# A change to a kernel

A Trainium2 kernel in Tile. Each change is traced through the code before it is run; then its result is given, and at the end why.

## The kernel

This version passes the check below. Parts that the changes do not touch are left out, as marked.

~~~python
import math
from contextlib import ExitStack
from functools import partial
import numpy as np
import concourse.bass as bass
import concourse.tile as tile
from concourse import mybir
from concourse.masks import make_identity
from concourse._compat import with_exitstack
F32 = mybir.dt.float32
BF16 = mybir.dt.bfloat16
I32 = mybir.dt.int32
# ... lines 13 to 17 left out
P = 128
# ... lines 19 to 21 left out
E = 8
CAP = 256
NCH = CAP // 128
DH = 256
H1 = 8
FF = 512
NFC = FF // P
FEW = 512
NFEW = FEW // P
# ... lines 31 to 57 left out
):
    nc = tc.nc
    B, S, D = h.shape
    N = B * S
    NT = N // P
    NBLK = NT // 4
    assert S == 2 * P and D == P
    x_dram = h.rearrange("b s d -> (b s) d").rearrange("(t p) d -> p t d", p=P)
    o_dram = out.rearrange("b s d -> (b s) d").rearrange("(t p) d -> p t d", p=P)
    const = ctx.enter_context(tc.tile_pool(name="const", bufs=1))
    xpool = ctx.enter_context(tc.tile_pool(name="xpool", bufs=1))
    w1pool = ctx.enter_context(tc.tile_pool(name="w1pool", bufs=1))
    dram = ctx.enter_context(tc.tile_pool(name="dram", bufs=1, space=DRAM))
    def bc(ap, shape):
        return ap.to_broadcast(list(shape))
# ... lines 73 to 78 left out
    ident = const.tile([P, P], F32)
# ... lines 80 to 84 left out
    before = const.tile([P, P], F32)
# ... lines 86 to 106 left out
    slots = const.tile([P, FEW], F32)
    nc.gpsimd.iota(slots, pattern=[[1, FEW]], base=0, channel_multiplier=0, allow_small_or_imprecise_dtypes=True)
# ... lines 109 to 119 left out
    carry = const.tile([P, E, NT], F32)
    nc.vector.memset(carry, 1.0)
    nc.vector.memset(carry[:, :, 0:1], 0.0)
    WR = D + E
    xtab = dram.tile([N + FEW, WR], F32)
    ytab = dram.tile([N + CAP, D], F32)
    acc = dram.tile([N + FEW, D], F32)
    big = ctx.enter_context(tc.tile_pool(name="big", bufs=1))
    wk = ctx.enter_context(tc.tile_pool(name="wk", bufs=2))
    ps = ctx.enter_context(tc.tile_pool(name="ps", bufs=8, space=PSUM))
    def bank(shape, name="sc"):
        return ps.tile(shape, F32, tag="sc", name=name)
    chain = {"on": False}
    class InOrder:
        def __init__(self, engine):
            self.engine = engine
            self.last = None
        def __getattr__(self, name):
            f = getattr(self.engine, name)
            def issue(*args, **kw):
                ins = f(*args, **kw)
                if chain["on"] and self.last is not None:
                    tc.add_manual_dep(
                        ins.ins,
                        self.last.name,
# ... lines 145 to 147 left out
                self.last = ins.ins if chain["on"] else None
                return ins
            return issue
    pe, dve, act, pool, sp = (InOrder(e) for e in (nc.tensor, nc.vector, nc.scalar, nc.gpsimd, nc.sync))
    def matmul(*args, **kw):
        return pe.matmul(*args, **kw)
    def transpose(*args):
        return pe.transpose(*args)
    def tt(o, a, b, op, eng=None):
        (eng or dve).tensor_tensor(o, a, b, op)
    xnw = big.tile([P, NT, WR], F32, tag="xnw")
    xnT = big.tile([P, N], F32)
    def ln_stats(mv, t, k):
        st = wk.tile([P, 6], F32, tag="lnst", bufs=4, name="st")
        dve.bn_stats(st, x[:, t, :])
        dve.bn_aggr(mv[:, k, :], st)
    def rsqrt_of(o, var):
# ... lines 165 to 168 left out
        pool.tensor_scalar(o.bitcast(I32), v.bitcast(I32), -0.5, 1597463007.0, ALU.mult, ALU.add)
        for _ in range(3):
            tt(z, o, o, ALU.mult, pool)
            tt(z, z, v, ALU.mult, pool)
            pool.tensor_scalar(z, z, -0.5, 1.5, ALU.mult, ALU.add)
            tt(o, o, z, ALU.mult, pool)
    def normalize(o, t, mv, rstd, k):
        dve.tensor_scalar(o, x[:, t, :], mv[:, k, 0:1], rstd[:, k : k + 1], ALU.subtract, ALU.mult)
    mv0 = big.tile([P, NT, 2], F32)
    rstd0 = big.tile([P, NT], F32)
    def transpose0(i):
        pT = bank([P, 4, P], "pT")
        for k in range(4):
            transpose(pT[:, k, :], xnw[:, 4 * i + k, 0:D], ident)
        act.copy(xnT[:, 512 * i : 512 * i + 512], pT.rearrange("p k n -> p (k n)"))
    def inverse0(i):
        ts = slice(4 * i, 4 * i + 4)
        rsqrt_of(rstd0[:, ts], mv0[:, ts, 1])
    def normalize0(i, ks):
        for t in range(4 * i + ks[0], 4 * i + ks[-1] + 1):
            normalize(xnw[:, t, 0:D], t, mv0, rstd0, t)
# ... lines 190 to 192 left out
    dve.tensor_reduce(r32, ident.rearrange("p (j r) -> p r j", j=4), AX.X, ALU.add)
# ... lines 194 to 196 left out
    dve.tensor_scalar(qm, km, 1.0 / math.sqrt(D), None, ALU.mult)
    kone = r32[:, 16:17]
    spread = w1pool.tile([H0, H0, 8], F32)
    dve.tensor_copy(spread, bc(ident[0:H0, 0:H0].unsqueeze(2), [H0, H0, 8]))
# ... lines 201 to 207 left out
    for n, c0 in ((0, 0), (1, 2 * D)):
# ... lines 209 to 212 left out
            )
    wo_sb = w1pool.tile([P, D], F32)
    for s in range(2):
        for a in range(2):
            for j in range(4):
                r, hd = 64 * s + 32 * a + 8 * j, 8 * (8 * s + 2 * j + a)
                sp.dma_start(wo_sb[r : r + 8, :], Wo[hd : hd + 8, :])
    rw_sb = w1pool.tile([E, D], F32)
    sp.dma_start(rw_sb, router_w)
    rb_sb = w1pool.tile([P, E], F32)
    sp.dma_start(rb_sb, router_b.partition_broadcast(P))
    zeros = big.tile([P, NFEW, WR], F32)
# ... lines 225 to 231 stand in the diff
    def loads0():
        for e in range(0, E, 4):
            es = slice(e, e + 4)
            for k, src in ((0, W), (1, V)):
                for c in range(2):
                    e2 = slice(e + 2 * c, e + 2 * c + 2)
                    sp.dma_start(WV_sb[:, k, e2], src[e2].rearrange("e d f -> d e f"))
                    yield
            for c in range(2):
                e2 = slice(e + 2 * c, e + 2 * c + 2)
                sp.dma_start(Wout_sb[:, e2], W_out[e2].rearrange("e (c p) d -> p e c d", p=P))
                yield
# ... lines 244 to 247 left out
    for i, wsrc in enumerate((Wq, Wk, Wv)):
        sp.dma_start(wst[:, i, :], wsrc.rearrange("h d e -> (h d) e"))
    rW1_sb = w1pool.tile([P, D], F32)
    sp.dma_start(rW1_sb, rW1)
    rW2_sb = w1pool.tile([P, D], F32)
    sp.dma_start(rW2_sb, rW2)
    gnw_sb = w1pool.tile([P, 1], F32)
    sp.dma_start(gnw_sb, gn_w.unsqueeze(1))
    gnb_sb = w1pool.tile([P, 1], F32)
    sp.dma_start(gnb_sb, gn_b.unsqueeze(1))
    wr_sb = w1pool.tile([P, E], F32)
    sp.dma_start(wr_sb, Wr)
    br_sb = w1pool.tile([P, E], F32)
    sp.dma_start(br_sb, br.partition_broadcast(P))
    b1_sb = w1pool.tile([E * NFC, P], F32)
    sp.dma_start(b1_sb, fb1.rearrange("e (c p) -> (e c) p", p=P))
    b2_sb = w1pool.tile([E, D], F32)
    sp.dma_start(b2_sb, fb2)
# ... lines 266 to 268 left out
    def project(n):
        cols = slice(S * n, S * n + S)
        kU = wk.tile([P, 2, S], F32, tag="kU", name="kU")
        qM = wk.tile([P, 2, 2, S], F32, tag="qM", name="qM")
        pq = bank([P, 2, S], "pq")
        pk = bank([P, 2, S], "pk")
        for m, o in ((0, pq), (1, pk)):
            for s in range(2):
                matmul(o[:, s, :], lhsT=wqk[:, m, s, :], rhs=xnT[:, cols], start=True, stop=True)
        for a in range(2):
            act.activation(qM[:, :, a, :], pq, AF.Copy, scale=qm[:, a : a + 1])
        dve.tensor_scalar(kU, pk, kone, None, ALU.add)
        return kU, qM, vas[n % 3]
    def project_v(n):
        pv = bank([P, 2, P], "pv")
        for t in range(2):
            matmul(
                pv[:, t, :],
                lhsT=xnT[:, S * n + t * P : S * n + t * P + P],
                rhs=wqvk_sb[:, D : 2 * D],
# ... lines 289 to 293 left out
    def top(ops, u, js, nm):
        kU, qM, _ = ops
        banks = {j: bank([P, 512], "top") for j in js}
        todo = {j: [] for j in js}
        for j in js:
            r = slice(32 * j, 32 * j + 32)
            if u == 0:
                matmul(banks[j], lhsT=ident_bf, rhs=cmask.rearrange("p j k -> p (j k)"), start=True, stop=True)
                out = banks[j].rearrange("p (s a k) -> p s a k", s=2, a=2)
                for s in range(2):
                    for a in range(2):
                        todo[j].append((out[:, s, a], qM[r, s, a, 0:P], kU[r, s, 0:P], False, P))
            else:
# ... lines 307 to 309 left out
                for a in range(2):
                    todo[j].append((out[:, a], qM[r, s, a, P:S], kU[r, s, :], False, S))
        def after():
            for j in js:
                if u == 0:
                    o = nm[:, 0].rearrange("p (h j) -> p h j", j=4)[:, :, j]
                    i = banks[j].rearrange("p (a k) -> p a k", k=P)
                else:
                    o = nm[:, 1].rearrange("p (h j) -> p h j", j=4)[:, 2 * u - 2 : 2 * u, j]
                    i = banks[j].rearrange("p (a k) -> p a k", a=2)
                dve.tensor_reduce(o, i, AX.X, ALU.max, negate=True)
        return todo, after
    def top_rows(ops, nm):
        qM = ops[1]
        pm = bank([16, S], "pm")
        for c in range(2):
            transpose(pm[:, c * P : c * P + P], nm[:, c, :], ident)
        mT = wk.tile([16, S], F32, tag="mT", name="mT")
        dve.tensor_copy(mT, pm)
        for s in range(2):
            for a in range(2):
                h0 = 8 * s + 4 * a
                sp.dma_start(qM[16:P:32, s, a, :], mT[h0 : h0 + 4, :])
    def weights(ops, u, js, pts):
        kU, qM, _ = ops
        if u not in pts:
            pts[u] = wk.tile([P, 4, 512], F32, tag="pt1" if u == 0 else "pt0", bufs=1 if u == 0 else 2, name="pt")
        pt = pts[u]
        banks = {j: bank([P, 512], "wts") for j in js}
        todo = {j: [] for j in js}
# ... lines 340 to 348 left out
        def after():
            for j in js:
                act.activation(pt[:, j, :], banks[j], AF.Exp)
            diag = pt[:, js[0] : js[0] + 2, :]
            if u == 0:
                diag, m = diag.rearrange("p j (a q) -> p (j a) q", q=P), 8
            else:
                diag, m = diag.rearrange("p j (a q) -> p (j a) q", q=S)[:, :, 0:P], 4
            return pool.affine_select(
                out=diag,
                in_=diag,
                compare_op=ALU.is_ge,
                fill=0.0,
                base=0,
                pattern=[[0, m], [1, P]],
                channel_multiplier=-1,
            )
        return todo, after
    def together(*parts):
        todo = {}
        for t, _ in parts:
# ... lines 370 to 377 left out
    def values(ops, s, pts, num, dd):
# ... lines 379 to 396 left out
        sv = wk.tile([P, 2, S], F32, tag="sv", name="sv")
        act.copy(sv, av)
        sp.dma_start(dd[8 * s : 8 * s + 8, :].rearrange("(a j) q -> j a q", a=2), sv[2:P:32, :, :])
        for a in range(2):
            r = slice(64 * s + 32 * a, 64 * s + 32 * a + 32)
            sp.dma_start(num[r, :], sv[a:P:4, a, :])
    def denominators(dd):
        dc = wk.tile([P, 32], F32, tag="dc", name="dc")
        sp.dma_start(dc, dd.rearrange("r (c q) -> (r c) q", q=32))
        yield
        yield
        dr = wk.tile([P, 32], F32, tag="dr", name="dr")
        dve.reciprocal(dr, dc)
        di = dram.tile([H0, S], F32, tag="di", bufs=3, name="di")
        sp.dma_start(di.rearrange("r (c q) -> (r c) q", q=32), dr)
        yield
        yield
        den = wk.tile([H0, S], F32, tag="den", name="den")
        sp.dma_start(den, di)
        held["den"] = den
        yield
    def divide(num, den):
        pd = bank([P, S], "pd")
        matmul(pd, lhsT=spread.rearrange("r g d -> r (g d)"), rhs=den, start=True, stop=True)
        wv = wk.tile([P, S], F32, tag="wv", name="wv")
        tt(wv, num, pd, ALU.mult)
        return wv
    def project_out(n, wv):
        po = bank([P, 2, P], "po")
        for c in range(2):
            matmul(po[:, c, :], lhsT=wv[:, c * P : c * P + P], rhs=wo_sb, start=True, stop=True)
        t = 2 * n
        tt(x[:, t : t + 2, :], po, x[:, t : t + 2, :], ALU.add)
    idx = big.tile([P, E, NCH], I32)
    idx1 = big.tile([P, E, NFEW], I32)
    def pairwise(v, tie, nt, tags):
        vj = bc(v.unsqueeze(2), [P, nt, E, E])
        vi = bc(v.unsqueeze(3), [P, nt, E, E])
# ... lines 435 to 437 left out
        tt(g, vj, vi, ALU.is_gt)
        tt(q4, vj, vi, ALU.is_equal)
        tt(q, q, bc(tie.rearrange("p i j -> p (i j)").unsqueeze(1), [P, nt, E * E]), ALU.mult)
# ... lines 441 to 443 left out
    dve.tensor_scalar(rev, eid, -1.0, float(E), ALU.mult, ALU.add)
    lg = wk.tile([P, NT, E], F32, tag="xn1", bufs=1, name="lg")
    rwT = w1pool.tile([P, E], F32)
    def logits(i):
        plog = bank([P, 4, E], "plog")
        for k in range(4):
            t = 4 * i + k
            matmul(plog[:, k, :], lhsT=xnT[:, t * P : t * P + P], rhs=rwT, start=True, stop=True)
        tt(lg[:, 4 * i : 4 * i + 4, :], plog, bc(rb_sb.unsqueeze(1), [P, 4, E]), ALU.add)
    def load_router():
        prw = bank([P, 512], "prw")
        transpose(prw[:, 0:E], rw_sb, ident[0:E, 0:E])
        dve.tensor_copy(rwT, prw[:, 0:E])
    def choose():
        ra = wk.tile([P, 4, NT, E], F32, tag="qTm", name="ra")
        pick = ra[:, 0:2]
        eq, rest = ra[:, 2], ra[:, 3]
        val = wk.tile([P, 2, NT], F32, tag="rt", bufs=3, name="val")
        src = lg
        for k in range(2):
            dve.tensor_reduce(val[:, k, :], src, AX.X, ALU.max)
            tt(eq, src, bc(val[:, k, :].unsqueeze(2), [P, NT, E]), ALU.is_equal)
            tt(eq, eq, bc(rev.unsqueeze(1), [P, NT, E]), ALU.mult)
            yield
            at_ = wk.tile([P, NT], F32, tag="rt", bufs=3, name="at_")
            dve.tensor_reduce(at_, eq, AX.X, ALU.max)
            tt(pick[:, k], eq, bc(at_.unsqueeze(2), [P, NT, E]), ALU.is_equal)
            if k == 0:
                dve.scalar_tensor_tensor(rest, pick[:, 0], -3.0e38, lg, ALU.mult, ALU.add)
                src = rest
            yield
        asg = wk.tile([P, E, NT], F32, tag="qs", name="asg")
        tt(asg.rearrange("p e t -> p t e"), pick[:, 0], pick[:, 1], ALU.add)
        ed = wk.tile([P, NT], F32, tag="rt", bufs=3, name="ed")
        tt(ed, val[:, 1, :], val[:, 0, :], ALU.subtract)
        act.activation(ed, ed, AF.Exp)
        yield
        w0 = wk.tile([P, NT], F32, tag="rt", bufs=3, name="w0")
        dve.tensor_scalar(w0, ed, 1.0, None, ALU.add)
        dve.reciprocal(w0, w0)
        tt(ed, ed, w0, ALU.mult)
        for k, w in ((0, w0), (1, ed)):
            tt(pick[:, k], pick[:, k], bc(w.unsqueeze(2), [P, NT, E]), ALU.mult)
        yield
        tt(xnw[:, :, D : D + E], pick[:, 0], pick[:, 1], ALU.add)
        table = xtab[0:N, :].rearrange("(t p) d -> p t d", p=P)
        find = search(asg, NCH)
        for q in range(8):
            ts = slice(4 * q, 4 * q + 4)
# ... lines 493 to 499 stand in the diff
        matmul(pcnt[:, 1, :], lhsT=ones, rhs=asg_f, start=True, stop=True)
        tot = wk.tile([P, E * NT], F32, tag="qs", name="tot")
        dve.tensor_copy(tot, pcnt[:, 1, :])
        come = wk.tile([P, E * NT], F32, tag="sq", name="come")
        tt(come, pcnt[:, 0, :], asg_f, ALU.add)
        run = wk.tile([P, E, NT], F32, tag="s", name="run")
        run_f = run.rearrange("p e t -> p (e t)")
        dve.tensor_tensor_scan(run_f, carry.rearrange("p e t -> p (e t)"), tot, 0.0, ALU.mult, ALU.add)
        yield
        tt(tot, run_f, tot, ALU.subtract, pool)
        tt(come, come, tot, ALU.add, pool)
        slot_no = bc(slotc[:, 0:nch].unsqueeze(1), [P, E, nch])
        void = wk.tile([P, E, nch], F32, tag="void", bufs=1, name="void")
        tt(void, slot_no, bc(run[:, :, NT - 1 : NT], [P, E, nch]), ALU.is_ge)
        row = wk.tile([P, nch], F32, tag="row", bufs=1, name="row")
        dve.tensor_scalar(row, slotc[:, 0:nch], float(N - (P - 1)), None, ALU.add)
        tt(void, void, bc(row.unsqueeze(1), [P, E, nch]), ALU.mult)
        held["run"] = run
        yield
        yield
        pcT = bank([P, 512], "pcT")
        for h in range(2):
            transpose(pcT[:, h * P : h * P + P], come[:, h * P : h * P + P], ident)
            matmul(
                pcT[:, 2 * P + h : 2 * P + h + 1],
                lhsT=tot[0:1, h * P : h * P + P],
                rhs=ones[0:1, 0:1],
                start=True,
                stop=True,
                skip_group_check=True,
            )
        by = wk.tile([P, 2, P], F32, tag="sq", name="by")
        dve.tensor_copy(by, pcT[:, 0 : 2 * P].rearrange("p (h k) -> p h k", h=2))
        lim = wk.tile([P, 4], F32, tag="lim", bufs=1, name="lim")
        dve.tensor_copy(lim[:, 0:2], pcT[:, 2 * P : 2 * P + 2])
        tag, slot = "kT" if nch == NCH else "qTm", slots[:, 0 : nch * P]
        within = wk.tile([P, 2, nch * P], F32, tag=tag, name="within")
# ... lines 537 to 545 stand in the diff
        held["search"] = within, by, void
        yield
        yield
    def search_expert(e, nch=NCH, idx=idx):
        within, by, void = held["search"]
        pw = bank([P, nch, P], "pw")
        r = slice(32 * (e % 4), 32 * (e % 4) + 32)
        for c in range(nch):
            matmul(
                pw[:, c, :],
                lhsT=within[r, e // 4, c * P : c * P + P],
                rhs=by[r, e // 4, :],
                start=True,
                stop=True,
            )
        leq = wk.tile([P, nch, P - 1], BF16, tag="gp" if nch > NCH else "pw_g", bufs=1 if nch > NCH else 2, name="leq")
        tt(leq, pw[:, :, 0 : P - 1], bc(slotc[:, 0:nch].unsqueeze(2), [P, nch, P - 1]), ALU.is_le)
        o = wk.tile([P, nch], F32, tag="slot", name="slot")
        dve.tensor_reduce(o, leq, AX.X, ALU.add)
        tt(o, o, pw[:, :, P - 1], ALU.add)
        tt(o, o, void[:, e, :], ALU.add, pool)
# ... lines 567 to 572 stand in the diff
        xk = held["xk"][:, e % 3]
        for c in range(NCH):
            pool.indirect_dma_start(
                out=xk[:, c, :],
                out_offset=None,
                in_=xtab,
                in_offset=bass.IndirectOffsetOnAxis(ap=idx[:, e, c : c + 1], axis=0),
            )
        held[e] = [xk]
    def expert_a(e):
        xk = held[e][0]
        pxs = bank([P, CAP], "pxs")
        for c in range(NCH):
            transpose(pxs[:, c * P : c * P + P], xk[:, c, 0:D], ident)
        xsT = wk.tile([P, CAP], F32, tag="sq", name="xsT")
        act.copy(xsT, pxs)
        held[e] = [xk, xsT]
    def expert_b(e):
        xsT = held[e].pop()
        pb = bank([P, 2, CAP], "pb")
        pa = bank([P, 2, CAP], "pa")
# ... lines 594 to 597 left out
        act.activation(sb, pb, AF.Tanh, scale=0.5)
        hT = wk.tile([P, 2, CAP], F32, tag="s", name="ehT")
        dve.scalar_tensor_tensor(sb, sb, 1.0, pb, ALU.add, ALU.mult)
        dve.scalar_tensor_tensor(hT, sb, 0.5, pa, ALU.mult, ALU.mult)
        held[e].append(hT)
    def expert_c(e):
        xk, hT = held.pop(e)
        py = bank([P, 2, D], "py")
        for c in range(2):
            for f in range(2):
                matmul(
                    py[:, c, :],
                    lhsT=hT[:, f, c * P : c * P + P],
                    rhs=Wout_sb[:, e, f, :],
# ... lines 612 to 614 left out
        ys = wk.tile([P, 2, D], F32, tag="rg", name="ys")
        for c in range(2):
            act.activation(ys[:, c, :], py[:, c, :], AF.Copy, scale=xk[:, c, D + e : D + e + 1])
        held[e] = ys
    def scatter(e, c):
        pool.indirect_dma_start(
            out=ytab,
            out_offset=bass.IndirectOffsetOnAxis(ap=idx[:, e, c : c + 1], axis=0),
            in_=held[e][:, c, :],
            in_offset=None,
            compute_op=ALU.add,
        )
    def experts():
        steps = [search_expert, gather, None, expert_a, expert_b, expert_c]
        steps += [partial(scatter, c=c) for c in range(NCH)]
        for portion in range(2 * E + len(steps) - 2):
            for k in reversed(range(len(steps))):
                e, odd = divmod(portion - k, 2)
# ... lines 633 to 635 left out
    def combine(i):
        pool.dma_start(
            out=x[:, 4 * i : 4 * i + 4, :],
            in_=ytab[512 * i : 512 * i + 512, :].rearrange("(t p) d -> p t d", p=P),
            accum_op=ALU.add,
        )
        yield
    lin = np.linspace(np.log(1.0 / 512.0), np.log(1.0 / 32.0), H1)
# ... lines 644 to 647 left out
    kdec = w1pool.tile([P, H1], F32)
    wqk1 = w1pool.tile([P, 2, H1, 16], F32)
    wtok = w1pool.tile([P, 2 * D + E], F32)
    avg = w1pool.tile([P, H1], F32)
    b1T = w1pool.tile([P, E * NFC], F32)
    vms = [w1pool.tile([P, 2, 4, 4, 16], F32, name=f"vm{k}") for k in range(3)]
    prob = big.tile([P, NT, E], F32)
    gate = big.tile([P, NT, E], F32)
    retd = [dram.tile([P, 512], F32, name=f"retd{i}") for i in range(NBLK)]
    gstd = [dram.tile([H1, 512], F32, name=f"gstd{i}") for i in range(NBLK)]
    def prepare1():
        lrow = w1pool.tile([P, H1], F32)
        for hd in range(H1):
            pool.memset(lrow[:, hd : hd + 1], lng[hd])
# ... lines 662 to 666 left out
        act.activation(kdec, lrow, AF.Exp, scale=back)
        lmine = w1pool.tile([P, H1], F32)
        tt(lmine, lrow, blk16, ALU.mult)
        lcol = w1pool.tile([P, 2], F32)
        dve.tensor_reduce(lcol[:, 0:1], lmine, AX.X, ALU.add)
        dve.tensor_scalar(lcol[:, 1:2], lcol[:, 0:1], -1.0, None, ALU.mult)
        yield
        act.activation(qpow, ahead, AF.Exp, scale=lcol[:, 0:1])
        act.activation(kpow, ahead, AF.Exp, scale=lcol[:, 1:2])
        vmean = w1pool.tile([P, 1], F32)
        dve.tensor_reduce(vmean, wst[:, 2, :], AX.X, ALU.add)
        dve.tensor_scalar(vmean, vmean, 1.0 / 16.0, None, ALU.mult)
# ... lines 679 to 704 left out
    def transpose1(i, xn1):
        pT = bank([P, 4, P], "pT")
# ... lines 707 to 709 left out
    def retention_in(i):
        cols = slice(512 * i, 512 * i + 512)
        pq = bank([P, 512], "pq1")
        matmul(pq, lhsT=wqk1[:, 0].rearrange("p h e -> p (h e)"), rhs=xnT[:, cols], start=True, stop=True)
        qTm = wk.tile([P, 2, 512], F32, tag="qTm", name="qTm")
# ... lines 715 to 721 left out
    def scores1(n, ops1, s, gs):
        qTm, kT = ops1
# ... lines 724 to 732 left out
        pool.affine_select(
# ... lines 734 to 736 left out
            fill=0.0,
# ... lines 738 to 768 left out
    def retained(n, ops1, s, tok, rg):
        qTm, _ = ops1
        vm, st = tok
        pret = bank([P, S], "pret")
        for t in range(2):
            for a in range(2):
                for j in range(4):
                    matmul(
# ... lines 777 to 781 left out
                        skip_group_check=True,
                    )
        c = slice((n % 2) * S + P, (n % 2) * S + S)
        for a in range(2):
            matmul(
                pret[:, P:S],
                lhsT=st.rearrange("p h d -> p (h d)"),
                rhs=qTm[:, a, c],
                start=False,
                stop=True,
                skip_group_check=True,
            )
        half = rg[:, (n % 2) * S : (n % 2) * S + S]
        tt(
            half.rearrange("p (c n) -> p c n", c=2),
            pret.rearrange("p (c n) -> p c n", c=2),
            bc(qpow.unsqueeze(1), [P, 2, P]),
            ALU.mult,
# ... lines 800 to 803 left out
    def variance(n, sq, pvar):
        matmul(pvar[:, (n % 2) * S : (n % 2) * S + S], lhsT=avg, rhs=sq, start=True, stop=True)
    def group_std(i, rg, pvar):
        sp.dma_start(retd[i], rg)
        v8 = wk.tile([H1, 512], F32, tag="v8", bufs=1, name="v8")
        act.copy(v8, pvar)
        dv = dram.tile([H1, 512], F32, tag="dv", bufs=2, name="dv")
        sp.dma_start(dv, v8)
        yield
        yield
        vc = wk.tile([P, 32], F32, tag="vc", name="vc")
        sp.dma_start(vc, dv.rearrange("r (c q) -> (r c) q", q=32))
        yield
        yield
        vr = wk.tile([P, 32], F32, tag="vr", name="vr")
        rsqrt_of(vr, vc)
        sp.dma_start(gstd[i].rearrange("r (c q) -> (r c) q", q=32), vr)
        yield
    def gates(i):
        p = prob[:, 4 * i : 4 * i + 4, :]
        red = wk.tile([P, 4], F32, tag="red", name="red")
        dve.tensor_reduce(red, p, AX.X, ALU.max)
        tt(p, p, bc(red.unsqueeze(2), [P, 4, E]), ALU.subtract)
        act.activation(p, p, AF.Exp)
        yield
        dve.tensor_reduce(red, p, AX.X, ALU.add)
        dve.reciprocal(red, red)
        tt(p, p, bc(red.unsqueeze(2), [P, 4, E]), ALU.mult)
        g = pairwise(p, lower_eq, 4, ("pw_g", "pw_q"))
        yield
        cnt = wk.tile([P, 4, E], F32, tag="cnt", name="cnt")
        gp = wk.tile([P, 4, E, E], F32, tag="gp", bufs=1, name="gp")
        tt(gp, g, bc(p.unsqueeze(2), [P, 4, E, E]), ALU.mult, pool)
        dve.tensor_reduce(cnt, g, AX.X, ALU.add)
        dve.tensor_scalar(cnt, cnt, 1.5, None, ALU.is_lt)
        yield
        cum = wk.tile([P, 4, E], F32, tag="cum", name="cum")
        dve.tensor_reduce(cum, gp, AX.X, ALU.add)
        dve.tensor_scalar(cum, cum, TOP_P, None, ALU.is_lt)
        tt(cum, cum, cnt, ALU.max)
        tt(gate[:, 4 * i : 4 * i + 4, :], p, cum, ALU.mult)
        rows = xtab[512 * i : 512 * i + 512, :].rearrange("(t p) d -> p t d", p=P)
        sp.dma_start(rows[:, :, D:WR], gate[:, 4 * i : 4 * i + 4, :])
        yield
    def layer1(i):
# ... lines 849 to 857 left out
        xn1 = wk.tile([P, 4, D], F32, tag="xn1", bufs=1, name="xn1")
# ... lines 859 to 861 left out
        rows = xtab[512 * i : 512 * i + 512, :].rearrange("(t p) d -> p t d", p=P)
        sp.dma_start(rows[:, :, 0:D], xn1)
# ... lines 864 to 867 left out
        rg = wk.tile([P, 512], F32, tag="rg", name="rg")
# ... lines 869 to 877 left out
        tok1 = tokens(2 * i + 1)
        scores1(2 * i + 1, ops1, s1, (0, 1))
        yield
        tok1 = state(tok1)
        scores1(2 * i + 1, ops1, s1, (2, 3))
        yield
        sq0 = retained(2 * i, ops1, s0, tok0, rg)
        yield
        pvar = bank([H1, 512], "pvar")
        sq1 = retained(2 * i + 1, ops1, s1, tok1, rg)
        yield
# ... lines 889 to 895 stand in the diff
        done.add(i)
    def norms0():
        for i in range(2, NBLK + 4):
            for half in range(2):
                if i < NBLK:
                    for t in (4 * i + 2 * half, 4 * i + 2 * half + 1):
                        ln_stats(mv0, t, t)
                    if half == 1:
                        inverse0(i)
                if 2 <= i - 2 < NBLK:
                    normalize0(i - 2, (2 * half, 2 * half + 1))
                if half == 0 and 2 <= i - 3 < NBLK:
                    transpose0(i - 3)
                if half == 1 and 2 <= i - 3 < NBLK:
# ... lines 910 to 915 left out
    def load1():
        for q in range(E):
            sp.dma_start(fW1_sb[:, q, :], fW1[q])
            yield
            sp.dma_start(fW2_sb[:, q, :, :], fW2[q].rearrange("(c p) d -> p c d", p=P))
            yield
            zero(acc, q)
            yield
    NF = 8
    def after(portion, *gens):
        return [portion, [g for g in gens]]
    beside = [after(0, loads0()), after(0, norms0(), choose(), experts()), after(22, prepare1())]
# ... lines 928 to 934 stand in the diff
                try:
                    next(gens[0])
                    break
# ... lines 938 to 943 stand in the diff
        ops[n] = project(n)
        project_v(n)
    maxima[0] = wk.tile([P, 2, 16], F32, tag="nm", name="nm")
    for u in range(3):
        together(top(ops[0], u, (0, 1), maxima[0]), top(ops[0], u, (2, 3), maxima[0]))
    top_rows(ops[0], maxima[0])
    chain["on"] = True
    prev = None
    fW1_sb = fW2_sb = None
    for n in range(B):
        pts = {}
        num = wk.tile([P, S], F32, tag="num", name="num")
        dd = dram.tile([H0, S], F32, tag="dd", bufs=3, name="dd")
        if n + 1 < B:
            maxima[n + 1] = wk.tile([P, 2, 16], F32, tag="nm", name="nm")
        sums = denominators(prev[1]) if prev is not None else iter(())
        for u in range(3):
            for js, others in (((0, 1), (2, 3)), ((2, 3), (0, 1))):
                parts = [weights(ops[n], u, others, pts)]
                if n + 1 < B:
                    parts.insert(0, top(ops[n + 1], u, js, maxima[n + 1]))
                together(*parts)
# ... lines 966 to 972 stand in the diff
            top_rows(ops[n + 1], maxima[n + 1])
        if n + 2 < B:
            project_v(n + 2)
        values(ops[n], 0, pts, num, dd)
        if prev is not None:
            wv = divide(prev[0], held["den"])
        values(ops[n], 1, pts, num, dd)
        fill()
        if prev is not None:
            project_out(n - 1, wv)
        prev = num, dd
        fill()
        if n == 8:
# ... lines 986 to 1128 stand in the diff
                for i in range(NBLK):
                    add_gathered(i)
            for i in range(NBLK):
                dense(i, e)
# ... lines 1133 to 1145 stand in the diff
    "L0_attn_Wo",
    "L0_ffn_router_w",
    "L0_ffn_router_b",
    "L0_ffn_W",
    "L0_ffn_V",
    "L0_ffn_W_out",
    "L1_attn_Wq",
    "L1_attn_Wk",
    "L1_attn_Wv",
    "L1_attn_W1",
    "L1_attn_W2",
    "L1_attn_gn_w",
# ... lines 1158 to 1166 left out
def kernel(**inputs):
    import concourse.bacc as _bacc
    from concourse.bass_utils import run_bass_kernel_spmd as _run
    nc = _bacc.Bacc("TRN2", target_bir_lowering=False, num_devices=1)
    arrays, args = {}, []
    for name in _INS:
        a = np.ascontiguousarray(inputs[name])
        arrays[f"in_{name}_dram"] = a
        args.append(
            nc.dram_tensor(f"in_{name}_dram", a.shape, mybir.dt.from_np(a.dtype), kind="ExternalInput").ap()
        )
    for i, (shape, dtype) in enumerate(_OUTS):
        dt = mybir.dt.from_np(np.dtype(dtype))
        args.append(nc.dram_tensor(f"out_{i}_dram", shape, dt, kind="ExternalOutput").ap())
# ... lines 1181 to 1185 left out
~~~

## The check

Each version is built for the chip and then run in the instruction-level simulator with its race detector on. The run must end, and the outputs must be finite and agree with the reference within bounds. A version can fail by a data race, a semaphore race, a deadlock, NaN or inf, wrong values, a read of memory that it has not written, or a refusal by the build. The simulator fills memory that was never written with NaN and refuses most reads of bytes that still belong to an earlier tile. Tile gives a tile its slot at its first write; tiles of one tag take their slots in the order in which the code first writes them, while other ready work may be reordered; a deadlock over slots is found when the kernel is built.

## Change 1, to the kernel above

~~~diff
--- before.py
+++ after.py
@@ -225,7 +225,7 @@
     pool.memset(zeros, 0.0)
     sp.dma_start(xtab[N : N + FEW, :].rearrange("(p r) d -> p r d", p=P), zeros)
     WV_sb = big.tile([P, 2, E, DH], F32, tag="WV")
-    Wout_sb = big.tile([P, E, DH // P, D], F32)
+    Wout_sb = big.tile([P, E, DH // P, D], F32, tag="Wout")
     def zero(table, q):
         part = table[q * N // 8 : (q + 1) * N // 8, :].rearrange("(p r) d -> p r d", p=P)
         sp.dma_start(part, zeros[:, :, 0:D])
@@ -493,7 +493,7 @@
             sp.dma_start(table[:, ts, :], xnw[:, ts, :])
             next(find, None)
             yield
-    def search(asg, nch):
+    def search(asg, nch, both=False):
         pcnt = bank([P, 2, E * NT], "pcnt")
         asg_f = asg.rearrange("p e t -> p (e t)")
         matmul(pcnt[:, 0, :], lhsT=before, rhs=asg_f, start=True, stop=True)
@@ -537,9 +537,10 @@
         pool.tensor_copy(lim[:, 2:4], by[:, :, P - 1])
         past = wk.tile([P, 2, nch * P], F32, tag=tag, name="past")
         for h in range(2):
-            pool.tensor_scalar(within[:, h, :], slot, lim[:, h : h + 1], None, ALU.is_ge)
-            pool.tensor_scalar(past[:, h, :], slot, lim[:, 2 + h : 3 + h], None, ALU.is_ge)
-        tt(within, within, past, ALU.subtract, pool)
+            eng = dve if both and h == 0 else pool
+            eng.tensor_scalar(within[:, h, :], slot, lim[:, h : h + 1], None, ALU.is_ge)
+            eng.tensor_scalar(past[:, h, :], slot, lim[:, 2 + h : 3 + h], None, ALU.is_ge)
+            tt(within[:, h, :], within[:, h, :], past[:, h, :], ALU.subtract, eng)
         yield
         for h in range(2):
             pool.tensor_copy(by[:, h, P - 1 : P], tile0)
@@ -567,6 +568,7 @@
         pool.tensor_copy(idx[:, e, :], o)
     held = {}
     done = set()
+    counts = big.tile([1, E], I32)
     def gather(e):
         if e == 0:
             held["xk"] = wk.tile([P, 3, NCH, WR], F32, tag="qTm", name="xk")
@@ -889,7 +891,10 @@
         variance(2 * i, sq0, pvar)
         variance(2 * i + 1, sq1, pvar)
         yield
-        later = group_std(i, rg, pvar), gates(i)
+        later = [group_std(i, rg, pvar), gates(i)]
+        if i == NBLK - 1:
+            held["later"] = later
+            return
         while later:
             later = [g for g in later if next(g, later) is not later]
             yield
@@ -928,7 +933,7 @@
     starts = [max(58 + 10 * i, (2 * i + 2) * NF + 3) for i in range(NBLK)]
     beside += [after(starts[i], combine(i)) for i in range(NBLK)]
     beside += [after(starts[i] + 4, layer1(i)) for i in range(NBLK - 1)]
-    at = {"portion": 0}
+    at = {"portion": 0, "us": 0.0}
     def fill():
         for start, gens in beside:
             while gens and start <= at["portion"]:
@@ -938,6 +943,176 @@
                 except StopIteration:
                     gens.pop(0)
         at["portion"] += 1
+    loads = {}
+    def load_gating(i):
+        if i == 0:
+            loads["most"] = wk.tile([P, 4, 512], F32, tag="pt1", bufs=1, name="loads")
+        if i % 3 < 2:
+            rb, gs = loads["most"][:, 2 * (i % 3)], loads["most"][:, 2 * (i % 3) + 1]
+        else:
+            rb, gs = (wk.tile([P, 512], F32, tag="gs", bufs=2, name=name) for name in ("rb", "gs"))
+        sp.dma_start(rb, retd[i])
+        sp.dma_start(gs, bc(gstd[i].unsqueeze(1), [H1, 16, 512]))
+        loads[i] = rb, gs
+    def gate_in(i):
+        rb, gs = loads.pop(i)
+        cols = slice(512 * i, 512 * i + 512)
+        pg = bank([P, 512], "pg")
+        matmul(pg, lhsT=rW1_sb, rhs=xnT[:, cols], start=True, stop=True)
+        rT = wk.tile([P, 512], F32, tag="qM", name="rT")
+        dve.scalar_tensor_tensor(rT, rb, gnw_sb, gs, ALU.mult, ALU.mult)
+        dve.tensor_scalar(rT, rT, gnb_sb, None, ALU.add)
+        si = wk.tile([P, 512], F32, tag="kU", name="si")
+        act.activation(si, pg, AF.Tanh, scale=0.5)
+        dve.scalar_tensor_tensor(si, si, 1.0, pg, ALU.add, ALU.mult)
+        dve.scalar_tensor_tensor(rT, si, 0.5, rT, ALU.mult, ALU.add)
+        pgt = bank([E, 4, P], "pgt")
+        for k in range(4):
+            transpose(pgt[:, k, :], gate[:, 4 * i + k, :], ident)
+        gT = wk.tile([E, 4, P], F32, tag="sv", name="gT")
+        act.copy(gT, pgt)
+        loads[i] = rT, gT
+    def gate_out(i):
+        rT, gT = loads.pop(i)
+        xb = x[:, 4 * i : 4 * i + 4, :]
+        po = bank([P, 4, P], "po1")
+        for k in range(4):
+            matmul(
+                po[:, k, :],
+                lhsT=rT[:, k * P : k * P + P],
+                rhs=rW2_sb,
+                start=(k == 0),
+                stop=False,
+                skip_group_check=True,
+            )
+        for k in range(4):
+            matmul(po[:, k, :], lhsT=gT[:, k, :], rhs=b2_sb, start=False, stop=True, skip_group_check=True)
+        tt(xb, po, xb, ALU.add)
+    def expert(e, xT):
+        if at["portion"] < NF * B:
+            hT = big.tile([P, NFC, 512], F32, tag="Wout", name="hT")
+        else:
+            hT = wk.tile([P, NFC, 512], F32, tag="pt0", name="hT")
+        for f in range(NFC):
+            ph = bank([P, 512], "ph")
+            matmul(ph, lhsT=fW1_sb[:, e, f * P : f * P + P], rhs=xT, start=True, stop=True)
+            bias = b1T[:, e * NFC + f : e * NFC + f + 1]
+            if f % 4 == 3:
+                dve.tensor_scalar(hT[:, f, :], ph, bias, 0.0, ALU.add, ALU.max)
+            else:
+                act.activation(hT[:, f, :], ph, AF.Relu, bias=bias)
+        py = bank([P, 4, P], "py1")
+        for k in range(4):
+            for f in range(NFC):
+                matmul(
+                    py[:, k, :],
+                    lhsT=hT[:, f, k * P : k * P + P],
+                    rhs=fW2_sb[:, e, f, :],
+                    start=(f == 0),
+                    stop=(f == NFC - 1),
+                )
+        return py
+    def dense(i, e):
+        py = expert(e, xnT[:, 512 * i : 512 * i + 512])
+        for k in range(4):
+            t = 4 * i + k
+            dve.scalar_tensor_tensor(
+                x[:, t, :], py[:, k, :], gate[:, t, e : e + 1], x[:, t, :], ALU.mult, ALU.add
+            )
+    xcs = {}
+    def gather1(e):
+        if e % 3 == 0:
+            tag = ("s", "s", "qTm")[e // 3]
+            xcs["of"] = wk.tile([P, 3 if e + 1 < E - 1 else 1, NFEW, WR], F32, tag=tag, name="xc")
+        xc = xcs["of"][:, e % 3]
+        for c in range(NFEW):
+            pool.indirect_dma_start(
+                out=xc[:, c, :],
+                out_offset=None,
+                in_=xtab,
+                in_offset=bass.IndirectOffsetOnAxis(ap=idx1[:, e, c : c + 1], axis=0),
+            )
+        xcs[e] = xc
+    def gathered(e, xc):
+        pT = bank([P, NFEW, P], "pT")
+        for c in range(NFEW):
+            transpose(pT[:, c, :], xc[:, c, 0:D], ident)
+        xcT = wk.tile([P, FEW], F32, tag="kU", name="xcT")
+        act.copy(xcT, pT.rearrange("p k n -> p (k n)"))
+        py = expert(e, xcT)
+        ys = wk.tile([P, NFEW, D], F32, tag="rg", name="ys1")
+        for c in range(NFEW):
+            act.activation(ys[:, c, :], py[:, c, :], AF.Copy, scale=xc[:, c, D + e : D + e + 1])
+            pool.indirect_dma_start(
+                out=acc,
+                out_offset=bass.IndirectOffsetOnAxis(ap=idx1[:, e, c : c + 1], axis=0),
+                in_=ys[:, c, :],
+                in_offset=None,
+                compute_op=ALU.add,
+            )
+    def add_gathered(i):
+        pool.dma_start(
+            out=x[:, 4 * i : 4 * i + 4, :],
+            in_=acc[512 * i : 512 * i + 512, :].rearrange("(t p) d -> p t d", p=P),
+            accum_op=ALU.add,
+        )
+    def store(i):
+        sp.dma_start(o_dram[:, 4 * i : 4 * i + 4, :], x[:, 4 * i : 4 * i + 4, :])
+    def last():
+        for _ in denominators(prev[1]):
+            yield 1.5
+        wv = divide(prev[0], held["den"])
+        yield 1.0
+        project_out(B - 1, wv)
+        for portion, _ in enumerate(layer1(NBLK - 1)):
+            yield 1.5 if portion < 7 else 0.5
+        std, top_p = held["later"]
+        for k, _ in enumerate(top_p):
+            next(std)
+            yield 2.0
+        asg = wk.tile([P, E, NT], F32, tag="qs", name="asg1")
+        dve.tensor_scalar(asg.rearrange("p e t -> p t e"), gate, 0.0, None, ALU.is_gt)
+        next(std, None)
+        yield 1.0
+        for k, _ in enumerate(search(asg, NFEW, both=True)):
+            if "run" in held:
+                dve.tensor_copy(counts, held.pop("run")[0:1, :, NT - 1])
+            if k not in (2, 5):
+                yield (2.0, 1.5, 0.0, 3.5, 0.0)[k]
+            next(std, None)
+        for _ in std:
+            pass
+        done.add(NBLK - 1)
+        for e in range(E - 1):
+            search_expert(e, NFEW, idx1)
+            gather1(e)
+            yield 1.0
+    def turn(us):
+        at["us"] += us
+        while at["us"] > 0 and other:
+            cost, what, i = other[0]
+            if i not in done:
+                at["us"] = 0.0
+                return
+            other.pop(0)
+            what(i)
+            at["us"] -= cost
+    def whole(i):
+        dense(i, E - 1)
+    WHOLE, IN, OUT = 7.4, 1.4, 2.0
+    other = [(WHOLE, whole, i) for i in range(4)]
+    other += [(0.0, load_gating, 0), (0.0, load_gating, 1)]
+    for i in range(NBLK):
+        if i < NBLK - 1:
+            other.append((IN, gate_in, i))
+        if i + 2 < NBLK - 1:
+            other.append((0.0, load_gating, i + 2))
+        if i > 0:
+            other.append((OUT, gate_out, i - 1))
+        if i in (3, 5):
+            other.append((WHOLE, whole, 4 + i // 5))
+    n = NBLK - 1
+    other += [(0.0, load_gating, n), (WHOLE, whole, n - 1), (IN, gate_in, n), (WHOLE, whole, n), (OUT, gate_out, n)]
     ops = {}
     maxima = {}
     for n in range(2):
@@ -966,7 +1141,7 @@
                 next(sums, None)
                 fill()
                 if n + 1 == B:
-                    fill()
+                    turn(4.5)
         if n + 2 < B:
             ops[n + 2] = project(n + 2)
         if n + 1 < B:
@@ -986,143 +1161,14 @@
             fW1_sb = big.tile([P, E, FF], F32, tag="WV", name="fW1_sb")
             fW2_sb = big.tile([P, E, NFC, D], F32, tag="xnw", name="fW2_sb")
             beside.append(after(0, load1()))
-    def gated(i):
-        rb = wk.tile([P, 512], F32, tag="rg", name="rb")
-        sp.dma_start(rb, retd[i])
-        gs = wk.tile([P, 512], F32, tag="gs", bufs=2, name="gs")
-        for hd in range(H1):
-            sp.dma_start(gs[16 * hd : 16 * hd + 16, :], gstd[i][hd].partition_broadcast(16))
-        yield
-        cols = slice(512 * i, 512 * i + 512)
-        xb = x[:, 4 * i : 4 * i + 4, :]
-        pg = bank([P, 512], "pg")
-        matmul(pg, lhsT=rW1_sb, rhs=xnT[:, cols], start=True, stop=True)
-        si = wk.tile([P, 512], F32, tag="kU", name="si")
-        act.activation(si, pg, AF.Tanh, scale=0.5)
-        dve.scalar_tensor_tensor(si, si, 1.0, pg, ALU.add, ALU.mult)
-        rT = wk.tile([P, 512], F32, tag="qM", name="rT")
-        dve.scalar_tensor_tensor(rT, rb, gnw_sb, gs, ALU.mult, ALU.mult)
-        dve.tensor_scalar(rT, rT, gnb_sb, None, ALU.add)
-        dve.scalar_tensor_tensor(rT, si, 0.5, rT, ALU.mult, ALU.add)
-        pgt = bank([E, 4, P], "pgt")
-        for k in range(4):
-            transpose(pgt[:, k, :], gate[:, 4 * i + k, :], ident)
-        gT = wk.tile([E, 4, P], F32, tag="sv", name="gT")
-        act.copy(gT, pgt)
-        yield
-        po = bank([P, 4, P], "po1")
-        for k in range(4):
-            matmul(po[:, k, :], lhsT=rT[:, k * P : k * P + P], rhs=rW2_sb, start=True, stop=False)
-            matmul(po[:, k, :], lhsT=gT[:, k, :], rhs=b2_sb, start=False, stop=True)
-        tt(xb, po, xb, ALU.add)
-        yield
-    def expert(e, xT):
-        hT = wk.tile([P, NFC, 512], F32, tag="pt0", name="hT")
-        for f in range(NFC):
-            ph = bank([P, 512], "ph")
-            matmul(ph, lhsT=fW1_sb[:, e, f * P : f * P + P], rhs=xT, start=True, stop=True)
-            bias = b1T[:, e * NFC + f : e * NFC + f + 1]
-            if f % 4 == 3:
-                dve.tensor_scalar(hT[:, f, :], ph, bias, 0.0, ALU.add, ALU.max)
-            else:
-                act.activation(hT[:, f, :], ph, AF.Relu, bias=bias)
-        py = bank([P, 4, P], "py1")
-        for k in range(4):
-            for f in range(NFC):
-                matmul(
-                    py[:, k, :],
-                    lhsT=hT[:, f, k * P : k * P + P],
-                    rhs=fW2_sb[:, e, f, :],
-                    start=(f == 0),
-                    stop=(f == NFC - 1),
-                )
-        return py
-    def dense(i, e):
-        py = expert(e, xnT[:, 512 * i : 512 * i + 512])
-        for k in range(4):
-            t = 4 * i + k
-            dve.scalar_tensor_tensor(
-                x[:, t, :], py[:, k, :], gate[:, t, e : e + 1], x[:, t, :], ALU.mult, ALU.add
-            )
-    def gather1(e):
-        xc = wk.tile([P, NFEW, WR], F32, tag="s", name="xc")
-        for c in range(NFEW):
-            pool.indirect_dma_start(
-                out=xc[:, c, :],
-                out_offset=None,
-                in_=xtab,
-                in_offset=bass.IndirectOffsetOnAxis(ap=idx1[:, e, c : c + 1], axis=0),
-            )
-        return xc
-    def gathered(e, xc):
-        pT = bank([P, NFEW, P], "pT")
-        for c in range(NFEW):
-            transpose(pT[:, c, :], xc[:, c, 0:D], ident)
-        xcT = wk.tile([P, FEW], F32, tag="kU", name="xcT")
-        act.copy(xcT, pT.rearrange("p k n -> p (k n)"))
-        py = expert(e, xcT)
-        ys = wk.tile([P, NFEW, D], F32, tag="rg", name="ys1")
-        for c in range(NFEW):
-            act.activation(ys[:, c, :], py[:, c, :], AF.Copy, scale=xc[:, c, D + e : D + e + 1])
-            pool.indirect_dma_start(
-                out=acc,
-                out_offset=bass.IndirectOffsetOnAxis(ap=idx1[:, e, c : c + 1], axis=0),
-                in_=ys[:, c, :],
-                in_offset=None,
-                compute_op=ALU.add,
-            )
-    def add_gathered(i):
-        pool.dma_start(
-            out=x[:, 4 * i : 4 * i + 4, :],
-            in_=acc[512 * i : 512 * i + 512, :].rearrange("(t p) d -> p t d", p=P),
-            accum_op=ALU.add,
-        )
-    def store(i):
-        sp.dma_start(o_dram[:, 4 * i : 4 * i + 4, :], x[:, 4 * i : 4 * i + 4, :])
-    def last():
-        yield from denominators(prev[1])
-        wv = divide(prev[0], held["den"])
-        yield
-        project_out(B - 1, wv)
-        yield
-        yield from layer1(NBLK - 1)
-        asg = wk.tile([P, E, NT], F32, tag="qs", name="asg1")
-        dve.tensor_scalar(asg.rearrange("p e t -> p t e"), gate, 0.0, None, ALU.is_gt)
-        for _ in search(asg, NFEW):
-            if "run" in held:
-                dve.tensor_copy(counts, held.pop("run")[0:1, :, NT - 1])
-            yield
-        for e in range(E - 1):
-            search_expert(e, NFEW, idx1)
-            yield
-    def whole(i):
-        dense(i, E - 1)
-        yield
-    def beside_last():
-        todo = [(i, gated(i)) for i in range(NBLK)] + [(i, whole(i)) for i in range(NBLK)]
-        active = []
-        while todo or active:
-            for item in [t for t in todo if t[0] in done][: 2 - len(active)]:
-                todo.remove(item)
-                active.append(item[1])
-            if active:
-                g = active.pop(0)
-                if next(g, held) is held:
-                    continue
-                active.append(g)
-            yield
-    counts = big.tile([1, E], I32)
     held.pop("run")
-    beside.append(after(0, last()))
-    other = beside_last()
-    while any(gens for _, gens in beside):
+    for us in last():
         fill()
-        next(other, None)
-    for _ in other:
-        pass
+        turn(us)
+    while other:
+        turn(8.0)
     chain["on"] = False
     few = [nc.values_load(counts[0:1, e : e + 1], min_val=0, max_val=N) for e in range(E - 1)]
-    xc = {e: gather1(e) for e in range(2)}
     for e in range(E - 1):
         with tc.If(few[e] > FEW) as many:
             if e == E - 2:
@@ -1133,13 +1179,11 @@
                 if e == E - 2:
                     store(i)
         with many.Else():
-            gathered(e, xc.pop(e))
+            gathered(e, xcs[e])
             if e == E - 2:
                 for i in range(NBLK):
                     add_gathered(i)
                     store(i)
-        if e + 2 < E - 1:
-            xc[e + 2] = gather1(e + 2)
 _INS = [
     "L0_attn_h",
     "L0_attn_Wqvk",
~~~

### Trace

**Step 1. The hunks in order.**
- `Wout_sb` gets tag `"Wout"` in `big` (bufs=1).
- `search` gains `both`: half h=0 of `within` and `past` can go to `dve`.
- `counts` is created earlier.
- `layer1(NBLK-1)` leaves its two generators in `held["later"]` and returns.
- `at` gains `"us"`.
- New definitions: `load_gating` (tags `pt1`, `gs`), `gate_in` (`qM`, `kU`, `sv`), `gate_out` (one bank), `expert` (`hT` in `Wout` or `pt0`), `gather1` (tags `s`, `qTm`), `last` with costs, `turn` and the list `other`.
- In the last trip of the n loop, the second `fill()` becomes `turn(4.5)`.
- The tail runs `last()`, then drains `other`. The branches use `xcs[e]`.

**Step 2. Sizes.** `pcnt` is `[P, 2, E * NT]`, and one bank holds 512 fp32. NT=32 fills it, which agrees with `c * P` over `h in range(2)` covering 256 columns. So N=4096, NBLK=8, B=16, NF*B=128. Each n has six fills in the u loop and two after it, so the portion is 120 on entering n=15 and 128 after it.

**Step 3. Can `load_gating(0)` take `pt1` too early?** `pt1` has one slot, held by `pts[0]` of n=15 until `values(ops[n], 1, ...)`. If the load were issued inside the u loop, the in-order `sp` chain would block. The `den` load could sit behind it, `divide` on PE would wait for `den`, and `values(…, 1)` stands after `divide`: a cycle.

The budget by hand, with WHOLE=7.4:
- Turn 1: 4.5, whole(0), −2.9.
- Turn 2: 1.6, whole(1), −5.8.
- Turn 3: −1.3, nothing.
- Turn 4: 3.2, whole(2), −4.2.
- Turn 5: 0.3, whole(3), −7.1.
- Turn 6: −2.6, nothing.

A block missing from `done` only resets the budget to 0, so it delays work. No `load_gating` is issued in the loop. The first comes in `last()`, after both `values`, at −1.1 and then 0.4. The cycle does not form.

**Step 4. `hT`.** In the u loop the portion is 121 to 126 at the turns, so `if at["portion"] < NF * B` picks `Wout`. `pts` for u=1,2 hold both `pt0` slots there, so that choice matters. `hT` is 4·512·4 = 8192 bytes and `Wout_sb` is 8·2·128·4 = 8192 bytes, so the slot does not grow. The experts' last reads of `Wout_sb` must be earlier in program order: `combine(0)` at portion 58 already relies on the experts having scattered. After the loop the portion is at least 128 and `pt0` has no later attention reader.

**Step 5. Readiness.** layer1(3) starts at max(88, 67)+4 = 92; layer1(6) at 122. `combine(7)` starts at 131, the fourth fill of `last()`. `layer1(7)` begins on the seventh resume, so it follows combine and `project_out(15)`. layer1(6) is twelve portions ahead of layer1(7), so its `gates` writes precede the `asg` line and all gathers. The drain `while other: turn(8.0)` has no fill, and would spin if a block were missing, but `done.add(NBLK - 1)` and layer1(6) come well before it.

**Step 6. Generators.** `gates` yields four times and `group_std` five. `next(std)` without a default runs four times, so no StopIteration escapes; later calls carry `None`. `search` yields at the scan, twice after `held["run"]`, once after `within`, and twice at the end: k=0..5. The tuple has five entries and k=5 is excluded. At k=1 `"run"` is present (the old one was popped), so `counts` is written before `values_load`.

**Step 7. `search` on two engines.** `within[:, 0]` and `past[:, 0]` go to DVE, half 1 to Pool. DVE reads `lim[:, 2]`, written by Pool, a dependency that Tile tracks. `tensor_scalar` with [P,1] pointers on SBUF is legal on DVE. The halves are disjoint and each subtraction uses its own half.

**Step 8. The order in `other`.** Loads 0 and 1, gate_in 0, load 2, gate_in 1, load 3, gate_out 0, gate_in 2, load 4, and so on up to load 6 at i=4. Load 3 rewrites places 0 and 1 of `most` after gate_in 0 has read them; load 6 after gate_in 3; load 7 takes places 2 and 3 after gate_in 4. `rT` and `gT` (two slots) are live for at most i and i−1, since gate_out(i−1) precedes gate_in(i+1). Every waiter stands after the use it waits for.

**Step 9. `gate_out` in PSUM.** k=0 uses `start=True`, k=1..3 `start=False`, then four bias matmuls. The Trainium skill's PSUM page says that `first_mm` clears the bits of the whole bank over the written quadrants, and a later write without it overwrites where the bit is clear. So k=1..3 overwrite, and the bias matmuls add. The PE chain fixes k=0 first. Values are right.

**Step 10. The `gs` load.** Source `bc(gstd[i].unsqueeze(1), [H1, 16, 512])`, destination `[128, 512]`. Row 16·h+r receives head h, as the removed loop wrote. Both have 65,536 elements, and a DMA source may repeat. The shapes differ in rank, though; the printed code shows no other such pair, and the Trainium skill does not say whether the builder asks for equal shapes. This remains the open point.

**Step 11. Early gathers.** `xc` tiles: e=0 gives 3 experts in `s`, e=3 gives 3 in the other `s` slot, e=6 gives 1 in `qTm`. Each is 3·4·136·4 = 6528 bytes, or 2176 for the last. No later tile takes `s`; `run` is released once `tot`, `void` and `counts` have been formed. For `qTm`, `past` is free while `within` is read until search_expert(6), which precedes gather1(6). `xtab` is complete, with zero rows from N on. Whether `s` grows depends on a left-out shape, so no sum can be formed.

**Step 12. Banks.** `expert` needs four `ph` and one `py`; only `pvar` lives across yields, and its reader `act.copy(v8, pvar)` needs nothing later. Eight slots suffice.

**Step 13. Weighing.** No cycle, stale read or wrong value was found. The riskiest new access is the `pt1` tile of `load_gating(0)`, closed by the hand-run budget ending at −2.6 in the u loop. The residual risk is a build refusal over the rank mismatch in step 10, and space in `s`. The forecast is a pass.

Verdict before the run: it passes the check (chance of passing: 77 in 100).

### Result

The version passed the check. It also gave the right result on a Trainium2 chip.

## Why change 1 passed

A near version deadlocked:

~~~text
DeadlockException: Deadlock detected!
Tile loads_5444 (needed by I-5445, InstDMACopy from kernel.py::140) is waiting for a slot of tag 'pt1' of pool 'wk' (bufs=1); all of that tag's slots are held by pt_5116.
Tile si_5474 (needed by I-5475, InstActivation from kernel.py::140) is waiting for a slot of tag 'kU' of pool 'wk' (bufs=2); all of that tag's slots are held by kU_4666, si_5454.
If the tiles on a line above must be live at the same time, raise bufs= for their tag or give some of them another tag.
  line 1220, in kernel: with tile.TileContext(nc) as tc:
~~~

From that version to this one:

~~~diff
--- before.py
+++ after.py
@@ -226,5 +226,5 @@
     sp.dma_start(xtab[N : N + FEW, :].rearrange("(p r) d -> p r d", p=P), zeros)
     WV_sb = big.tile([P, 2, E, DH], F32, tag="WV")
-    Wout_sb = big.tile([P, E, DH // P, D], F32)
+    Wout_sb = big.tile([P, E, DH // P, D], F32, tag="Wout")
     def zero(table, q):
         part = table[q * N // 8 : (q + 1) * N // 8, :].rearrange("(p r) d -> p r d", p=P)
@@ -934,5 +934,5 @@
     beside += [after(starts[i], combine(i)) for i in range(NBLK)]
     beside += [after(starts[i] + 4, layer1(i)) for i in range(NBLK - 1)]
-    at = {"portion": 0}
+    at = {"portion": 0, "us": 0.0}
     def fill():
         for start, gens in beside:
@@ -990,5 +990,8 @@
         tt(xb, po, xb, ALU.add)
     def expert(e, xT):
-        hT = wk.tile([P, NFC, 512], F32, tag="pt0", name="hT")
+        if at["portion"] < NF * B:
+            hT = big.tile([P, NFC, 512], F32, tag="Wout", name="hT")
+        else:
+            hT = wk.tile([P, NFC, 512], F32, tag="pt0", name="hT")
         for f in range(NFC):
             ph = bank([P, 512], "ph")
@@ -1086,11 +1089,13 @@
             yield 1.0
     def turn(us):
-        while us > 0 and other:
+        at["us"] += us
+        while at["us"] > 0 and other:
             cost, what, i = other[0]
             if i not in done:
+                at["us"] = 0.0
                 return
             other.pop(0)
             what(i)
-            us -= cost
+            at["us"] -= cost
     def whole(i):
         dense(i, E - 1)
@@ -1137,5 +1142,5 @@
                 fill()
                 if n + 1 == B:
-                    turn(4.0)
+                    turn(4.5)
         if n + 2 < B:
             ops[n + 2] = project(n + 2)
~~~

It could most easily have broken at `load_gating(0)`: its `tag="pt1", bufs=1` tile needs the slot that `pts[0]` holds until n=15's `values`, which stand after the u loop.

In the near version `turn` keeps no debt. Each `turn(4.0)` runs one `whole` (4.0−7.4=−3.4), so four turns finish all four. The fifth then issues load_gating 0 and 1, gate_in 0, load 2, gate_in 1, load 3 and gate_out 0. The message shows this: `loads_5444` waits for `pt1`, held by `pt_5116`; `si_5474` waits for `kU`, held by `kU_4666` and `si_5454`, the earlier gate_in's. Likely the chained engines then could not reach the weights and `values` that would free `pt_5116` and `kU_4666`.

`at["us"] += us` carries the debt: −2.9, −5.8, −1.3, −4.2, −7.1, −2.6, so no load is issued inside the loop. This moves `whole(3)` to the fifth turn, when `pts` hold both `pt0` slots; `tag="Wout"` gives its `hT` other space.

The rule, from the message and the code: a tile must not be first written, in a chained order, ahead of the work that frees its slot, where the chained engines then could not reach that work.

The trace in hindsight. Step 3 decided it; its budget recounts correctly.

Step 3 is false in "The `den` load could sit behind it": a load can come at the fifth turn at the earliest, and the fifth `next(sums, None)`, just before it, already issues the `den` load. The cycle likely runs through gate_in and gate_out ahead of the remaining weights and `values`.

Step 4 is false in "`pts` for u=1,2 hold both `pt0` slots there" for portions 121 to 126: neither at 121 and 122, one at 123 and 124, both at 125 and 126.

Step 2 misquotes a slice: the loop `for h in range(2)` cuts `come` with `h * P`, not `c * P`. Its sizes stand.

The pass settles step 10's rank mismatch and step 11's space, which rested on a left-out shape.

To carry over. When a change issues later-phase work inside a chained loop under a cost budget, run the budget trip by trip, and check that no tile reaches a single-slot tag before the work that frees the slot has been issued.
